# A change to a kernel

A Trainium2 kernel in raw Bass. Each change is traced through the code before it is run; then its result is given, and at the end why.

## The inputs

From the reference program:

~~~python
kernel_name = 'mk_hybrid_d1_jaxref_r8_59cd37'
~~~

The reference program's inputs, by name, type and shape:

~~~text
L0_attn_a_resid: float32 [16, 256, 128]
L0_attn_a_norm_w: float32 [128]
L0_attn_a_skip_w: float32 [256, 128]
L0_attn_a_in_w: float32 [256, 128]
L0_attn_a_conv_w: float32 [256, 1, 4]
L0_attn_a_conv_b: float32 [256]
L0_attn_a_wd1: float32 [64, 256]
L0_attn_a_wd2: float32 [256, 64]
L0_attn_a_wd2_b: float32 [256]
L0_attn_a_wb: float32 [16, 256]
L0_attn_a_wc: float32 [16, 256]
L0_attn_a_A_log: float32 [256, 16]
L0_attn_a_W_D: float32 [256]
L0_attn_a_out_w: float32 [128, 256]
L0_attn_b_W: float32 [400, 128]
L0_ffn_wqkv: float32 [2, 128, 1536]
L0_ffn_q_scale: float32 [2, 64]
L0_ffn_k_scale: float32 [2, 64]
L0_ffn_wo: float32 [2, 512, 128]
L0_ffn_ln_g: float32 [2, 128]
L0_ffn_ln_b: float32 [2, 128]
L0_ffn_w1: float32 [2, 128, 682]
L0_ffn_b1: float32 [2, 682]
L0_ffn_w2: float32 [2, 341, 128]
L0_ffn_b2: float32 [2, 128]
~~~

## The kernel

This version passes the check below. Parts that the changes do not touch are left out, as marked.

~~~python
from contextlib import ExitStack
import concourse.bass as bass
from concourse import mybir
P = 128
F32 = mybir.dt.float32
BF16 = mybir.dt.bfloat16
ALU = mybir.AluOpType
ACT = mybir.ActivationFunctionType
AX = mybir.AxisListType
NSEQ, L, D = 16, 256, 128
T = L // P
E, NS, DD, CONV = 256, 16, 64, 4
EC = E // P
GN = 2
NG = NS // GN
H, DH, W = 8, 64, 64
INNER = H * DH
HID = int(D * 4 * 2 / 3)
HC = (HID + P - 1) // P
HR = [min(P, HID - c * P) for c in range(HC)]
PH, PS = 16, 8
PG = PH // 4
LN_EPS = 1e-5
AHEAD = 2
LN_PARTS = 2
LN_PART = NSEQ // LN_PARTS
CALLS = 2
class Stream:
    def __init__(self, sem, steps):
        self.sem, self.steps = sem, steps
        self.index = {s: n for n, s in enumerate(steps)}
        assert len(self.index) == len(steps)
        self.at = 0
        self.credit = AHEAD * len(steps)
    def __call__(self, i, step):
        return (i + (AHEAD - 1)) * len(self.steps) + (self.index[step] + 1)
    def all(self, i):
        return (i + AHEAD) * len(self.steps)
    def done(self, step):
        assert self.steps[self.at % len(self.steps)] == step, (self.steps[self.at % len(self.steps)], step)
        self.at += 1
        return self.sem, 1
class Stages:
    def __init__(self, new_sem, name, order, stages):
        self.order = order.split()
        self.stage = {s: n for n, st in enumerate(stages) for s in st.split()}
        self.streams = [Stream(new_sem(f"{name}_{n}"), mine) if mine else None for n, mine in
                        enumerate([[s for s in self.order if self.stage[s] == n] for n in range(len(stages))])]
    def at(self, i, step):
        stream = self.streams[self.stage[step]]
        return stream.sem, stream(i, step)
    def done(self, step):
        return self.streams[self.stage[step]].done(step)
def run_windows(eng, stages, step, count):
    n = 1 + max(stages.stage.values())
    def window(k, parity, live):
        for s in stages.order:
            lag = stages.stage[s]
            if lag in live:
                step(s, k - lag, (parity - lag) % 2)
    odd = (count - n + 1) % 2
    for k in range(1, n + odd):
        window(k, k % 2, range(min(k, n)))
    with eng.Fori(0, (count - n + 1) // 2) as p:
        for b in range(2):
            window(2 * p + (n + odd + b), (n + odd + b) % 2, range(n))
    for k in range(count + 1, count + n):
        window(k, k % 2, range(k - count, n))
F_STAGES = [
# ... lines 70 to 74 left out
F_ORDER = {
# ... lines 76 to 81 left out
P_STAGES = [
# ... lines 83 to 89 left out
P_ORDER = {
# ... lines 91 to 93 left out
    "pe": "bc00 s00 OT0 bc01 s01 OT1 bc02 s02 xT bc03 g s03 bc10 pT00 s10 o00 pT01 s11 o01 pT02 hgT bc11 s12 pT03 v "
        "bc12 s13 o02 o03 pT10 bc13 q0 pT11 o10 q1 pT12 o11 k0 pT13 o12 k1 o13",
    "act": "e00 ab00 e01 ab01 e02 xTe p00 ab02 abs e03 ab03 p01 exp ln ab10 p02 e10 ab11 p03 e11 ab12 e12 p10 "
        "ab13 p11 e13 qc0 p12 qc1 p13",
    "pool": "x"}
M_STAGES = [
    "sq me rr xr xT xTe xe skip gate xs u bc ue hi r1 mid mid2 lo z abs exp ln pos delta xx dx",
    "bc0 a0 c0 bx0 h0 hc0 y0 bc1 a1 c1 bx1 h1 hc1 y1 bc2 a2 c2 bx2 h2 hc2 y2 bc3 a3 c3 bx3 h3 hc3 y3 bc4 "
    "a4 c4 bx4 h4 hc4 y4 bc5 a5 c5 bx5 h5 hc5 y5 bc6 a6 c6 bx6 h6 hc6 y6 bc7 a7 c7 bx7 h7 hc7 y7",
    "ys yg out x"]
M_ORDER = {
    "dve": "ys bx0 xr h0 bx1 yg h1 bx2 x h2 bx3 h3 bx4 h4 bx5 ue h5 bx6 h6 bx7 hi h7 pos r1 mid2 delta mid lo",
    "pe": "bc0 bc1 xT bc2 xe bc3 out skip y0 bc4 u bc5 y1 bc6 y2 z y3 bc7 bc y4 y5 y6 y7",
    "act": "sq a0 c0 a1 c1 xTe a2 c2 a3 xs gate c3 a4 c4 a5 a6 c5 abs exp c6 a7 ln c7",
    "pool": "me rr hc0 hc1 hc2 hc3 hc4 hc5 hc6 xx hc7 dx"}
def run_layers(eng, stages, step, count):
    n = 1 + max(stages.stage.values())
    assert n == 3 and count % 2 == 0
    def window(k, parity, live, layer_of):
        for s in stages.order:
            lag = stages.stage[s]
            if lag in live:
                layer = layer_of(lag)
                step(s, layer, k - lag - layer * count, (parity - lag) % 2)
    for k in (1, 2):
        window(k, k % 2, range(k), lambda lag: 0)
    for layer in range(2):
        with eng.Fori(0, (count - 2) // 2) as p:
            for b in (1, 0):
                window(2 * p + (layer * count + 4 - b), b, range(n), lambda lag: layer)
        if layer == 0:
            for k in (count + 1, count + 2):
                window(k, k % 2, range(n), lambda lag: int(k - lag > count))
    for k in (2 * count + 1, 2 * count + 2):
        window(k, k % 2, range(k - 2 * count, n), lambda lag: 1)
def build(nc, ins, out):
    with ExitStack() as ctx:
        def sb(name, shape, dt=F32):
            return ctx.enter_context(nc.sbuf_tensor(name, shape, dt))
        m_ctx = ExitStack()
        def m_sb(name, shape, dt=F32):
            return m_ctx.enter_context(nc.sbuf_tensor(name, shape, dt))
        def sem(name):
            return ctx.enter_context(nc.semaphore(name))
        bank = [ctx.enter_context(nc.psum_tensor(f"bank{n}", [P, 512], F32)) for n in range(2)]
        pair = [ctx.enter_context(nc.psum_tensor(f"pair{n}", [P, 1024], F32)) for n in range(3)]
        X = sb("X", [P, NSEQ, L])
        Z = sb("Z", [P, NSEQ, L])
        ident = sb("ident", [P, P])
        identb = sb("identb", [P, P], BF16)
        sel = sb("sel", [96, 32, P], BF16)
# ... lines 145 to 159 left out
        const_set = sem("const_set")
        stored = sem("stored")
        consts = [(ident[:], "ident"), (identb[:], "identb"), (sel[:], "sel"), (band[:], "band"), (tri[:], "tri"),
                  (shift[:], "shift"), (carry[:], "carry")]
        mw = dict(
            in_w=sb("m_in_w", [P, E]), skip_w=sb("m_skip_w", [P, E]), wd1=sb("m_wd1", [P, EC, DD]),
            wbc=sb("m_wbc", [P, EC, 2 * NS]), wd2=sb("m_wd2", [DD, E]), out_w=sb("m_out_w", [P, EC, D]),
            norm_w=sb("m_norm_w", [P, 1]), conv_b=sb("m_conv_b", [P, EC]),
            wd2_b=sb("m_wd2_b", [P, EC]), A_log=sb("m_A_log", [P, EC, NS]), W_D=sb("m_W_D", [P, EC]))
        consts += [(t[:], "m_" + n) for n, t in mw.items()]
        m_A = sb("m_A", [P, EC, NS])
        m_a = sb("m_a", [P, 2, GN, EC, L])
        pe_m, act_m, dve_m, pool_m = (Stages(sem, "m_" + e, M_ORDER[e], M_STAGES) for e in ("pe", "act", "dve", "pool"))
        ln_stats, ln_z = sem("ln_stats"), sem("ln_z")
        ln_moments, ln_var, ln_centred, ln_rstd = (sem("ln_" + n) for n in ("moments", "var", "centred", "rstd"))
# ... lines 175 to 198 left out
        m_inc = m_sb("m_inc", [P, CONV, E])
        m_xT = m_sb("m_xT", [P, CONV - 1 + L])
        m_sq = m_sb("m_sq", [P, T, P])
        m_ss = m_sb("m_ss", [P, T])
        m_rr = m_sb("m_rr", [P, T])
        m_xr = m_sb("m_xr", [P, T, P])
        m_xs = m_sb("m_xs", [P, 2, EC, L])
        m_gate = m_sb("m_gate", [P, 2, EC, L])
        m_u = m_sb("m_u", [DD, L])
        m_r = m_sb("m_r", [32, 2, L])
        m_mid = m_sb("m_mid", [32, L], BF16)
        m_bc = m_sb("m_bc", [96, 2, L], BF16)
        m_t = m_sb("m_t", [P, 3, EC, L])
        m_pos = m_sb("m_pos", [P, EC, L])
        m_delta = m_sb("m_delta", [P, 2, EC, L])
        m_dx = m_sb("m_dx", [P, 2, EC, L])
        m_xx = m_sb("m_xx", [P, 2, L])
        m_bx = m_sb("m_bx", [P, 2, GN, EC, L])
        m_h = m_sb("m_h", [P, 2, GN, EC, L])
        m_c = m_sb("m_c", [P, 2, GN, L])
        m_hc = m_sb("m_hc", [P, 2, GN, EC, L])
        m_y = m_sb("m_y", [P, EC, L])
        m_yg = m_sb("m_yg", [P, EC, L])
        m_ctx.close()
# ... lines 223 to 268 left out
        def credit(eng, *streams):
            for s in streams:
                for t in s.streams if isinstance(s, Stages) else [s]:
                    if t:
                        eng.sem_inc(t.sem, t.credit)
        def half(t, k):
            return t[:, 512 * k:512 * k + 512]
        m_xe_ps = half(pair[0], 0).rearrange("p (c l) -> p c l", c=EC)
        m_sk_ps = half(pair[0], 1).rearrange("p (c l) -> p c l", c=EC)
        m_xT_ps = bank[0][:, 0:L]
        m_u_ps = bank[0][0:DD, 0:L]
        m_bc_ps = bank[0][0:2 * NS, L:2 * L]
        m_y_ps = bank[1][:].rearrange("p (c l) -> p c l", c=EC)
        def m_bcast(g, k):
            return half(pair[1 + g % 2], k).rearrange("p (n l) -> p n l", n=GN)
        def seq(t, i):
            return t[:, i - 1, :]
        def tiles(ap):
            return ap.rearrange("p (t d) -> p t d", t=T)
        def m_before(stages, i, step, g, back):
            return stages.at(i if g >= back else i - 1, f"{step}{(g - back) % NG}")
        M_LAST = NG - 1
        def m_pe(pe, s, i, b):
            k, g = s.rstrip("0123456789"), int("0" + s[len(s.rstrip("0123456789")):])
            if s == "xT":
                pe.wait_ge(*dve_m.at(i, "xr"))
                pe.wait_ge(*dve_m.at(i - 1, "lo"))
                for t in range(T):
                    mm = nc.tensor.transpose(m_xT_ps[:, t * P:t * P + P], m_xr[:, t, :], ident[:])
            elif s == "xe" or s == "skip":
                pe.wait_ge(*act_m.at(i, "xTe"))
                if s == "xe":
                    pe.wait_ge(const_set, 15)
                    pe.wait_ge(*dve_m.at(i - 1, "pos"))
                    for c in range(EC):
                        for j in range(CONV):
                            mm = nc.tensor.matmul(m_xe_ps[:, c, :], m_inc[:, j, c * P:c * P + P], m_xT[:, j:j + L],
                                                  start=j == 0, stop=j == CONV - 1)
                else:
                    pe.wait_ge(*act_m.at(i - 1, "gate"))
                    for c in range(EC):
                        mm = nc.tensor.matmul(m_sk_ps[:, c, :], mw["skip_w"][:, c * P:c * P + P], m_xT[:, CONV - 1:],
                                              start=True, stop=True)
            elif s == "u" or s == "bc":
                pe.wait_ge(*act_m.at(i, "xs"))
                o, w = (m_u_ps, mw["wd1"]) if s == "u" else (m_bc_ps, mw["wbc"])
                for c in range(EC):
                    mm = nc.tensor.matmul(o, w[:, c, :], m_xs[:, b, c, :], start=c == 0, stop=c == EC - 1)
            elif s == "z":
                pe.wait_ge(*dve_m.at(i, "ue"))
                pe.wait_ge(*act_m.at(i, "xs"))
                for c in range(EC):
                    mm = nc.tensor.matmul(m_xe_ps[:, c, :], mw["wd2"][:, c * P:c * P + P], m_u[:], start=True, stop=True)
            elif k == "bc":
                pe.wait_ge(*dve_m.at(i, "lo"))
                pe.wait_ge(*m_before(dve_m, i, "bx", g, 2))
                pe.wait_ge(*m_before(act_m, i, "c", g, 2))
                for c in range(2):
                    for n in range(GN):
                        mm = nc.tensor.matmul(m_bcast(g, c)[:, n, :], sel[:, c * NS + g * GN + n, :], m_bc[:, b, :],
                                              start=True, stop=True)
            elif k == "y":
                pe.wait_ge(*pool_m.at(i, f"hc{g}"))
                if g == 0:
                    pe.wait_ge(*dve_m.at(i - 1, "x"))
                for n in range(GN):
                    mm = nc.tensor.matmul(bank[1][:], ident[:], m_hc[:, g % 2, n].rearrange("p c l -> p (c l)"),
                                          start=g == 0 and n == 0, stop=g == NG - 1 and n == GN - 1)
            elif s == "out":
                pe.wait_ge(*dve_m.at(i, "yg"))
                for t in range(T):
                    for c in range(EC):
                        mm = nc.tensor.matmul(bank[1][:, t * P:t * P + P], m_yg[:, c, t * P:t * P + P],
                                              mw["out_w"][:, c, :], start=c == 0, stop=c == EC - 1)
            mm.then_inc(*pe_m.done(s))
        def m_act(act, s, i, b, z_at):
            k, g = s.rstrip("0123456789"), int("0" + s[len(s.rstrip("0123456789")):])
            if s == "sq":
                act.wait_ge(*pool_m.at(i - 1, "me"))
                for t in range(T):
                    op = nc.scalar.activation(m_sq[:, t, :], tiles(seq(Z, z_at))[:, t, :], ACT.Square,
                                              accum_out=m_ss[:, t:t + 1])
            elif s == "xTe":
                act.wait_ge(*pe_m.at(i, "xT"))
                act.wait_ge(*pe_m.at(i - 1, "skip"))
                op = nc.scalar.activation(m_xT[:, CONV - 1:], m_xT_ps, ACT.Copy, scale=mw["norm_w"][:])
            elif s == "gate":
                act.wait_ge(*pe_m.at(i, "skip"))
                act.wait_ge(*dve_m.at(i - 2, "yg"))
                op = nc.scalar.activation(m_gate[:, b], m_sk_ps, ACT.Silu)
                nc.scalar.preload_act_table_set("natural_log_exp_and_others")
            elif s == "xs":
                act.wait_ge(*pe_m.at(i, "xe"))
                act.wait_ge(*dve_m.at(i - 2, "ys"))
                for c in range(EC):
                    op = nc.scalar.activation(m_xs[:, b, c, :], m_xe_ps[:, c, :], ACT.Silu, bias=mw["conv_b"][:, c:c + 1])
            elif s == "abs":
                act.wait_ge(*pe_m.at(i, "z"))
                for c in range(EC):
                    op = nc.scalar.activation(m_t[:, 0, c, :], m_xe_ps[:, c, :], ACT.Abs, bias=mw["wd2_b"][:, c:c + 1])
            elif s == "exp":
                act.wait_ge(*act_m.at(i, "abs"))
                op = nc.scalar.activation(m_t[:, 1], m_t[:, 0], ACT.Exp, scale=-1.0)
            elif s == "ln":
                act.wait_ge(*act_m.at(i, "exp"))
                act.wait_ge(*dve_m.at(i - 1, "delta"))
                op = nc.scalar.activation(m_t[:, 2], m_t[:, 1], ACT.Ln, bias=ones[:, 0:1])
            elif k == "a":
                act.wait_ge(const_set, 14)
                act.wait_ge(*dve_m.at(i, "delta"))
                act.wait_ge(*m_before(dve_m, i, "h", g, 2))
                for n in range(GN):
                    for c in range(EC):
                        op = nc.scalar.activation(m_a[:, g % 2, n, c, 1:L], m_delta[:, b, c, 1:L], ACT.Exp,
                                                  scale=m_A[:, c, g * GN + n:g * GN + n + 1])
            elif k == "c":
                act.wait_ge(*pe_m.at(i, f"bc{g}"))
                act.wait_ge(*m_before(pool_m, i, "hc", g, 2))
                op = nc.scalar.activation(m_c[:, g % 2], m_bcast(g, 1), ACT.Copy)
            op.then_inc(*act_m.done(s))
        def m_dve(dve, s, i, b, z_at):
            k, g = s.rstrip("0123456789"), int("0" + s[len(s.rstrip("0123456789")):])
            if s == "xr":
                dve.wait_ge(*pool_m.at(i, "rr"))
                dve.wait_ge(*pe_m.at(i - 1, "xT"))
                for t in range(T):
                    op = nc.vector.tensor_scalar(m_xr[:, t, :], tiles(seq(Z, z_at))[:, t, :], m_rr[:, t:t + 1],
                                                 float(D) ** 0.5, ALU.mult, ALU.mult)
            elif s == "ue":
                dve.wait_ge(*pe_m.at(i, "u"))
                dve.wait_ge(*pe_m.at(i - 1, "z"))
                op = nc.vector.tensor_copy(m_u[:], m_u_ps)
            elif s == "hi":
                dve.wait_ge(*pe_m.at(i, "bc"))
                dve.wait_ge(*pe_m.at(i - 2, f"bc{M_LAST}"))
                op = nc.vector.tensor_copy(m_bc[0:32, b], m_bc_ps)
            elif s == "r1":
                dve.wait_ge(*dve_m.at(i, "hi"))
                op = nc.vector.tensor_tensor(m_r[:, 0], m_bc_ps, m_bc[0:32, b], ALU.subtract)
            elif s == "mid":
                dve.wait_ge(*dve_m.at(i, "r1"))
                op = nc.vector.tensor_copy(m_mid[:], m_r[:, 0])
            elif s == "mid2":
                dve.wait_ge(*dve_m.at(i, "r1"))
                op = nc.vector.tensor_copy(m_bc[32:64, b], m_r[:, 0])
            elif s == "lo":
                dve.wait_ge(*dve_m.at(i, "mid"))
                op = nc.vector.tensor_tensor(m_bc[64:96, b], m_r[:, 0], m_mid[:], ALU.subtract)
            elif s == "pos":
                dve.wait_ge(*act_m.at(i, "abs"))
                for c in range(EC):
                    op = nc.vector.tensor_scalar(m_pos[:, c, :], m_xe_ps[:, c, :], mw["wd2_b"][:, c:c + 1], 0.0,
                                                 ALU.add, ALU.max)
            elif s == "delta":
                dve.wait_ge(*dve_m.at(i, "pos"))
                dve.wait_ge(*act_m.at(i, "ln"))
                dve.wait_ge(*act_m.at(i - 2, f"a{M_LAST}"))
                op = nc.vector.tensor_tensor(m_delta[:, b], m_pos[:], m_t[:, 2], ALU.add)
            elif k == "bx":
                dve.wait_ge(*pe_m.at(i, f"bc{g}"))
                dve.wait_ge(*pool_m.at(i, "dx"))
                dve.wait_ge(*m_before(dve_m, i, "h", g, 2))
                op = nc.vector.tensor_tensor(m_bx[:, g % 2], m_dx[:, b].unsqueeze(1).broadcast_to([P, GN, EC, L]),
                                             m_bcast(g, 0).unsqueeze(2).broadcast_to([P, GN, EC, L]), ALU.mult)
            elif k == "h":
                dve.wait_ge(*dve_m.at(i, f"bx{g}"))
                dve.wait_ge(*act_m.at(i, f"a{g}"))
                dve.wait_ge(*m_before(pool_m, i, "hc", g, 2))
                flat = "p n c l -> p (n c l)"
                op = nc.vector.tensor_tensor_scan(m_h[:, g % 2].rearrange(flat), m_a[:, g % 2].rearrange(flat),
                                                  m_bx[:, g % 2].rearrange(flat), 0.0, ALU.mult, ALU.add)
            elif s == "ys":
                dve.wait_ge(*pe_m.at(i, f"y{M_LAST}"))
                for c in range(EC):
                    op = nc.vector.scalar_tensor_tensor(out=m_y[:, c, :], in0=m_xs[:, b, c, :], scalar=mw["W_D"][:, c:c + 1],
                                                        in1=m_y_ps[:, c, :], op0=ALU.mult, op1=ALU.add)
            elif s == "yg":
                dve.wait_ge(*dve_m.at(i, "ys"))
                dve.wait_ge(*pe_m.at(i - 1, "out"))
                op = nc.vector.tensor_tensor(m_yg[:], m_y[:], m_gate[:, b], ALU.mult)
            elif s == "x":
                dve.wait_ge(*pe_m.at(i, "out"))
                dve.wait_ge(*pool_m.at(i, "xx"))
                op = nc.vector.tensor_tensor(seq(X, z_at), m_xx[:, b], bank[1][:, 0:L], ALU.add)
            op.then_inc(*dve_m.done(s))
        def m_pool(pool, s, i, b, z_at):
            k, g = s.rstrip("0123456789"), int("0" + s[len(s.rstrip("0123456789")):])
            if s == "me":
                pool.wait_ge(*act_m.at(i, "sq"))
                pool.wait_ge(*dve_m.at(i - 1, "xr"))
                op = nc.gpsimd.tensor_tensor(m_rr[:], m_ss[:], eps_sum[:], ALU.add)
            elif s == "rr":
                pool.wait_ge(*pool_m.at(i, "me"))
                op = nc.gpsimd.tensor_tensor(m_rr[:], m_rr[:], mhalf[:, 0:T], ALU.pow)
            elif s == "xx":
                pool.wait_ge(*dve_m.at(i - 2, "x"))
                op = nc.gpsimd.tensor_tensor(m_xx[:, b], seq(X, z_at), seq(Z, z_at), ALU.add)
            elif s == "dx":
                pool.wait_ge(*dve_m.at(i, "delta"))
                pool.wait_ge(*dve_m.at(i - 2, f"bx{M_LAST}"))
                op = nc.gpsimd.tensor_tensor(m_dx[:, b], m_delta[:, b], m_xs[:, b], ALU.mult)
            elif k == "hc":
                pool.wait_ge(*dve_m.at(i, f"h{g}"))
                pool.wait_ge(*act_m.at(i, f"c{g}"))
                pool.wait_ge(*m_before(pe_m, i, "y", g, 2))
                for n in range(GN):
                    op = nc.gpsimd.tensor_tensor(m_hc[:, g % 2, n], m_h[:, g % 2, n],
                                                 m_c[:, g % 2, n].unsqueeze(1).broadcast_to([P, EC, L]), ALU.mult)
            op.then_inc(*pool_m.done(s))
        def ln_dve(dve, k, ready):
            dve.wait_ge(*ready)
            for i in range(NSEQ):
                for t in range(T):
                    op = nc.vector.bn_stats(lst[:, i, t, :], tiles(X[:, i, :])[:, t, :])
                op.then_inc(ln_stats, 1)
            for half_ in range(LN_PARTS):
                dve.wait_ge(ln_stats, k * NSEQ + (half_ + 1) * LN_PART)
                for i in range(half_ * LN_PART, (half_ + 1) * LN_PART):
                    for t in range(T):
                        op = nc.vector.bn_aggr(lmv[:, i, t, :], lst[:, i, t, :])
                op.then_inc(ln_moments, 1)
            for half_ in range(LN_PARTS):
                q = slice(half_ * LN_PART, (half_ + 1) * LN_PART)
                x, z = (v[:, q, :].rearrange("p i (t d) -> p (i t) d", t=T) for v in (X, Z))
                wide = [P, LN_PART * T, D]
                dve.wait_ge(ln_moments, k * LN_PARTS + half_ + 1)
                nc.vector.tensor_tensor(z, x, lmv[:, q, :, 0].rearrange("p i t -> p (i t)").unsqueeze(2)
                                        .broadcast_to(wide), ALU.subtract).then_inc(ln_centred, 1)
                dve.wait_ge(ln_centred, k * LN_PARTS + half_ + 1)
                dve.wait_ge(ln_rstd, k * LN_PARTS + half_ + 1)
                nc.vector.tensor_tensor(z, z, lrs[:, q, :].rearrange("p i t -> p (i t)").unsqueeze(2)
                                        .broadcast_to(wide), ALU.mult).then_inc(ln_z, LN_PART)
        def ln_pool(pool, k):
            for half_ in range(LN_PARTS):
                q = slice(half_ * LN_PART, (half_ + 1) * LN_PART)
                pool.wait_ge(ln_moments, k * LN_PARTS + half_ + 1)
                nc.gpsimd.tensor_tensor(lve[:, q, :], lmv[:, q, :, 1], eps[:].rearrange("p (i t) -> p i t", t=T),
                                        ALU.add).then_inc(ln_var, 1)
                pool.wait_ge(ln_var, k * LN_PARTS + half_ + 1)
                nc.gpsimd.tensor_tensor(lrs[:, q, :].rearrange("p i t -> p (i t)"),
                                        lve[:, q, :].rearrange("p i t -> p (i t)"),
                                        mhalf[:, 0:LN_PART * T], ALU.pow).then_inc(ln_rstd, 1)
        QK = pair[0][:].rearrange("p (x h d) -> p (x h) d", x=2, h=H)
        SC = pair[1][:].rearrange("p (j k) -> p j k", j=4)
        PT_PS = half(pair[2], 0)
        O_PS = half(pair[2], 1)
        KEYS = [(0, P), (P - W, L)]
        def slot(h):
            return (h % 2) * 2 + (h // 2) % 2
        def part_before(t, g):
            return (f"{t}{g - 1}" if g else f"{t - 1}1", 0) if (t, g) != (0, 0) else ("11", 1)
        def f_pe(pe, s, i, b, n):
# ... lines 521 to 526 left out
            elif k == "qk":
                t, = a
                pe.wait_ge(*dve_f.at(i, "hT"))
                pe.wait_ge(*(dve_f.at(i, "kn0") if t else dve_f.at(i - 1, "kn1")))
                if t == 0:
                    pe.wait_ge(f_first_loaded, 16 * len(f_first) * n)
# ... lines 533 to 542 left out
            elif k == "T":
                t, x = a
                pe.wait_ge(*dve_f.at(i, f"qs{t}"))
                pe.wait_ge(*act_f.at(i, "ve1" if (t, x) == (0, 0) else f"Te{t}0" if x else "Te01"))
                for c in range(4):
                    h = x * H + 2 * c
# ... lines 549 to 564 left out
            elif k == "pT":
# ... lines 566 to 569 left out
                else:
                    n, back = part_before(t, g)
                    pe.wait_ge(*(dve_f.at(i - back, f"pe{n}1") if n[0] == "1" else act_f.at(i - back, f"pe{n}0")))
                for j in range(4):
                    mm = nc.tensor.transpose(PT_PS[:, j * P:j * P + P], f_p[:, t, j, y * P:y * P + P], ident[:])
# ... lines 575 to 585 left out
            elif k == "oT":
                t, = a
                pe.wait_ge(*dve_f.at(i, f"on{t}1"))
                pe.wait_ge(*(act_f.at(i, "oe0") if t else dve_f.at(i - 1, "z2")))
                for c in range(4):
                    mm = nc.tensor.transpose(bank[1][:, c * P:c * P + P],
# ... lines 592 to 623 left out
        def f_act(act, s, i, b):
            k, a = s.rstrip("0123456789"), [int(x) for x in s[len(s.rstrip("0123456789")):]]
            if k == "sq":
                t, = a
                act.wait_ge(*pe_f.at(i, f"qk{t}"))
                act.wait_ge(*(dve_f.at(i, "ss0") if t else dve_f.at(i - 1, "ss1")))
                op = nc.scalar.activation(f_sq[:], pair[0][:], ACT.Square)
            elif k == "ve":
# ... lines 632 to 635 left out
            elif k == "Te":
# ... lines 637 to 639 left out
                T_PS = bank[0][:].rearrange("p (c k) -> p c k", c=4)
# ... lines 641 to 647 left out
            elif k == "p":
                t, g = a
                k0, k1 = KEYS[t]
                act.wait_ge(*dve_f.at(i, f"nm{t}{g}"))
                act.wait_ge(*(pe_f.at(i, f"pT{t}0{t}") if g else pe_f.at(i - 1, f"pT{t}1{t}")))
                for j in range(4):
                    op = nc.scalar.activation(f_p[:, t, j, k0:k1], SC[:, j, k0:k1], ACT.Exp, bias=f_nm[:, g, j:j + 1])
# ... lines 655 to 813 left out
        def p_head(g, j):
            return 4 * g + j
        def p_place(g, j):
            return 2 * (g // 2) + j % 2, 2 * (g % 2) + j // 2
        OT_PS = bank[1][:].rearrange("p (g q) -> p g q", g=PG)
        O_HEADS = bank[0][:].rearrange("p (h d) -> p h d", h=PH)
        def p_before(stages, i, step, t, g, back):
            n = PG * t + g - back
            return stages.at(i if n >= 0 else i - 1, f"{step}{n % (T * PG) // PG}{n % PG}")
        P_LAST = f"{T - 1}{PG - 1}"
        def p_pe(pe, s, i, b):
# ... lines 825 to 887 left out
            elif k == "OT":
                t, = a
                pe.wait_ge(*dve_p.at(i, "ot1"))
                pe.wait_ge(*(dve_p.at(i, "y0") if t else dve_p.at(i, "ot0")))
                for g in range(PG):
                    mm = nc.tensor.transpose(bank[0][:, g * P:g * P + P], p_oT[:, t, g, :], ident[:])
            mm.then_inc(*pe_p.done(s))
        def p_act(act, s, i, b):
            k, a = s.rstrip("0123456789"), [int(x) for x in s[len(s.rstrip("0123456789")):]]
            if s == "xTe":
                act.wait_ge(*pe_p.at(i, "xT"))
                act.wait_ge(*pe_p.at(i - 1, "v"))
                act.wait_ge(*pe_p.at(i - 1, "k1"))
# ... lines 901 to 904 left out
            elif s == "exp":
                act.wait_ge(*act_p.at(i, "abs"))
                op = nc.scalar.activation(p_t[:, 1], p_t[:, 0], ACT.Exp, scale=-1.0)
            elif s == "ln":
                act.wait_ge(*act_p.at(i, "exp"))
                act.wait_ge(*dve_p.at(i - 1, "lg"))
                op = nc.scalar.activation(p_t[:, 2], p_t[:, 1], ACT.Ln, bias=ones[0:PH, 0:1])
# ... lines 912 to 919 left out
            elif k == "e":
                t, g = a
                n = P * (t + 1)
                act.wait_ge(*pe_p.at(i, f"bc{t}{g}"))
                act.wait_ge(*dve_p.at(i, "he"))
                act.wait_ge(*p_before(dve_p, i, "u", t, g, 2))
# ... lines 926 to 945 left out
        def p_dve(dve, s, i, b, z_at):
            k, a = s.rstrip("0123456789"), [int(x) for x in s[len(s.rstrip("0123456789")):]]
            if s == "zc":
                dve.wait_ge(ln_z, 3 * NSEQ)
                dve.wait_ge(*pe_p.at(i - 1, "xT"))
                op = nc.vector.tensor_scalar(p_zc[:], seq(Z, z_at), 1.0, None, ALU.mult)
            elif s == "min":
                dve.wait_ge(*act_p.at(i, "abs"))
                dve.wait_ge(*dve_p.at(i - 1, "hg"))
                op = nc.vector.tensor_scalar(p_t[:, 3], bank[0][0:PH, 0:L], 0.0, None, ALU.min)
            elif s == "lg":
                dve.wait_ge(*act_p.at(i, "ln"))
                dve.wait_ge(*dve_p.at(i, "min"))
                op = nc.vector.tensor_tensor(p_t[:, 4], p_t[:, 3], p_t[:, 2], ALU.subtract)
# ... lines 960 to 966 left out
            elif s == "hi":
                dve.wait_ge(*dve_p.at(i, "hg"))
                dve.wait_ge(*pe_p.at(i - 2, "bc" + P_LAST))
                op = nc.vector.tensor_copy(p_g3[0:PH, b], p_hg[:])
            elif s == "r1":
                dve.wait_ge(*dve_p.at(i, "hi"))
                op = nc.vector.tensor_tensor(p_t[:, 4], p_hg[:], p_g3[0:PH, b], ALU.subtract)
            elif s == "mid":
                dve.wait_ge(*dve_p.at(i, "r1"))
                op = nc.vector.tensor_copy(p_mid[:], p_t[:, 4])
            elif s == "mid2":
                dve.wait_ge(*dve_p.at(i, "r1"))
                op = nc.vector.tensor_copy(p_g3[32:32 + PH, b], p_t[:, 4])
            elif s == "lo":
                dve.wait_ge(*dve_p.at(i, "mid"))
                op = nc.vector.tensor_tensor(p_g3[64:64 + PH, b], p_t[:, 4], p_mid[:], ALU.subtract)
            elif s == "he":
# ... lines 984 to 1036 left out
        def p_pool(pool, s, i, b, x_at):
            pool.wait_ge(*dve_p.at(i, "y1"))
            nc.gpsimd.tensor_tensor(seq(X, x_at), seq(X, x_at), p_y[:].rearrange("p t h d -> p (t h d)"),
                                    ALU.add).then_inc(*pool_p.done(s))
        block = ctx.enter_context(nc.Block())
        @block.sync
# ... lines 1043 to 1065 left out
        NC = len(consts)
        @block.tensor
        def _(pe):
            credit(pe, pe_m, pe_f, pe_p)
            pe.wait_ge(loaded, 16 * NC)
            run_windows(pe, pe_m, lambda s, i, b: m_pe(pe, s, i, b), NSEQ)
            for call in range(CALLS):
                if call:
                    run_windows(pe, pe_p, lambda s, i, b: p_pe(pe, s, i, b), NSEQ)
                run_layers(pe, pe_f, lambda s, layer, at, b: f_pe(pe, s, (2 * call + layer) * NSEQ + at, b,
                                                                  2 * call + layer + 1), NSEQ)
        @block.scalar
        def _(act):
            credit(act, act_m, act_f, act_p)
            act.wait_ge(loaded, 16 * NC)
            act.wait_ge(const_set, 12)
            nc.scalar.activation(m_A[:], mw["A_log"][:], ACT.Exp).then_inc(const_set, 1)
            act.wait_ge(ln_z, NSEQ)
            run_windows(act, act_m, lambda s, i, b: m_act(act, s, i, b, i), NSEQ)
            for call in range(CALLS):
                if call:
                    act.wait_ge(zeroed, 4)
                    nc.scalar.preload_act_table_set("natural_log_exp_and_others")
                    run_windows(act, act_p, lambda s, i, b: p_act(act, s, i, b), NSEQ)
                act.wait_ge(zeroed, 6 if call else 2)
                run_layers(act, act_f, lambda s, layer, at, b: f_act(act, s, (2 * call + layer) * NSEQ + at, b), NSEQ)
        @block.vector
        def _(dve):
            credit(dve, dve_m, dve_f, dve_p)
            ln_dve(dve, 0, (x_loaded, 16 * NSEQ))
            dve.wait_ge(loaded, 16 * NC)
            dve.wait_ge(const_set, 13)
            nc.vector.tensor_scalar(m_A[:], m_A[:], -1.0, None, ALU.mult).then_inc(const_set, 1)
            nc.vector.tensor_tensor(m_inc[:], m_taps[:], mw["in_w"][:].unsqueeze(1).broadcast_to([P, CONV, E]),
                                    ALU.mult).then_inc(const_set, 1)
            run_windows(dve, dve_m, lambda s, i, b: m_dve(dve, s, i, b, i), NSEQ)
            ln_dve(dve, 1, dve_m.at(NSEQ, "x"))
            for call in range(CALLS):
                if call:
                    run_windows(dve, dve_p, lambda s, i, b: p_dve(dve, s, i, b, i), NSEQ)
                    ln_dve(dve, 3, pool_p.at(NSEQ, "x"))
                dve.wait_ge(ln_z, (2 + 2 * call) * NSEQ)
# ... lines 1108 to 1110 left out
                for half_ in range(LN_PARTS):
                    q = slice(half_ * LN_PART, (half_ + 1) * LN_PART)
                    nc.vector.tensor_tensor(X[:, q, :], X[:, q, :], Z[:, q, :], ALU.add).then_inc(x_done, LN_PART)
                if call == 0:
                    ln_dve(dve, 2, (x_done, NSEQ))
        @block.gpsimd
        def _(pool):
            credit(pool, pool_m, pool_f, pool_p)
            nc.gpsimd.memset(ones[:], 1.0).then_inc(const_set, 1)
            nc.gpsimd.memset(mhalf[:], -0.5).then_inc(const_set, 1)
            nc.gpsimd.memset(m_xT[:, 0:CONV - 1], 0.0).then_inc(const_set, 1)
            nc.gpsimd.memset(m_a[:, :, :, :, 0:1], 0.0).then_inc(const_set, 1)
            nc.gpsimd.memset(f_hT[:, 0:1], 0.0).then_inc(const_set, 1)
            nc.gpsimd.memset(f_v[:, :, :, :, DH:DH + 1].rearrange("p b t h d -> p (b t) h d"), 1.0).then_inc(const_set, 1)
            nc.gpsimd.memset(f_p[:], 0.0).then_inc(const_set, 1)
            nc.gpsimd.memset(p_v[:, :, :, :, 0:PS + 1].rearrange("p b t h d -> p (b t) h d"), 1.0).then_inc(const_set, 1)
            nc.gpsimd.memset(p_v[:, :, :, :, PS + 1:].rearrange("p b t h d -> p (b t) h d"), 0.0).then_inc(const_set, 1)
            nc.gpsimd.memset(p_g3[:], 0.0).then_inc(const_set, 1)
            nc.gpsimd.memset(eps[:], LN_EPS).then_inc(const_set, 1)
            nc.gpsimd.memset(eps_sum[:], LN_EPS * D).then_inc(const_set, 1)
            pool.wait_ge(const_set, 12)
            ln_pool(pool, 0)
            run_windows(pool, pool_m, lambda s, i, b: m_pool(pool, s, i, b, i), NSEQ)
            ln_pool(pool, 1)
            for call in range(CALLS):
                if call:
                    run_windows(pool, pool_p, lambda s, i, b: p_pool(pool, s, i, b, i), NSEQ)
                    ln_pool(pool, 3)
                pool.wait_ge(*(pool_p.at(NSEQ, "x") if call else dve_m.at(NSEQ, "x")))
                for b in range(2):
                    nc.gpsimd.memset(f_qT[:, b], 0.0).then_inc(zeroed, 1)
# ... lines 1142 to 1150 left out
    sel = np.zeros((96, 32, P), np.float32)
# ... lines 1152 to 1175 left out
def lay_out(np, a):
    def chunks(w):
        return w.reshape(-1, P, w.shape[-1]).transpose(1, 0, 2)
    def col(v):
        return v.reshape(-1, P).T
    m, f = "L0_attn_a_", "L0_ffn_"
    out = {"x": a[m + "resid"]}
    out["m_in_w"] = a[m + "in_w"].T
    out["m_skip_w"] = a[m + "skip_w"].T
    out["m_wd1"] = chunks(a[m + "wd1"].T)
    out["m_wbc"] = chunks(np.concatenate([a[m + "wb"], a[m + "wc"]], 0).T)
    out["m_wd2"] = a[m + "wd2"].T
    out["m_out_w"] = chunks(a[m + "out_w"].T)
    out["m_norm_w"] = a[m + "norm_w"][:, None]
    out["m_taps"] = np.broadcast_to(a[m + "conv_w"][:, 0, :].T[None], (P, CONV, E))
    out["m_conv_b"] = col(a[m + "conv_b"])
    out["m_wd2_b"] = col(a[m + "wd2_b"])
    out["m_A_log"] = chunks(a[m + "A_log"])
    out["m_W_D"] = col(a[m + "W_D"])
    w = a["L0_attn_b_W"]
    qk = np.zeros((P, 2, PG, P), w.dtype)
    for x in range(2):
        for h in range(PH):
# ... lines 1199 to 1217 left out
def kernel(**inputs):
# ... lines 1219 to 1226 left out
    for name, v in arrays.items():
        v = np.ascontiguousarray(v)
        feeds[f"in_{name}"] = v
        ins[name] = nc.dram_tensor(f"in_{name}", v.shape, mb.dt.from_np(v.dtype), kind="ExternalInput").ap()
    out = nc.dram_tensor("out_x", (NSEQ, L, D), F32, kind="ExternalOutput").ap()
# ... lines 1232 to 1235 left out
~~~

## The check

Each version is built for the chip and then run in the instruction-level simulator with its race detector on. The run must end, and the outputs must be finite and agree with the reference within bounds. A version can fail by a data race, a semaphore race, a deadlock, NaN or inf, wrong values, a read of memory that it has not written, or a refusal by the build. The simulator fills memory that was never written with NaN and refuses most reads of bytes that still belong to an earlier tile.

## Change 1, to the kernel above

~~~diff
--- before.py
+++ after.py
@@ -97,14 +97,14 @@
         "ab13 p11 e13 qc0 p12 qc1 p13",
     "pool": "x"}
 M_STAGES = [
-    "sq me rr xr xT xTe xe skip gate xs u bc ue hi r1 mid mid2 lo z abs exp ln pos delta xx dx",
-    "bc0 a0 c0 bx0 h0 hc0 y0 bc1 a1 c1 bx1 h1 hc1 y1 bc2 a2 c2 bx2 h2 hc2 y2 bc3 a3 c3 bx3 h3 hc3 y3 bc4 "
-    "a4 c4 bx4 h4 hc4 y4 bc5 a5 c5 bx5 h5 hc5 y5 bc6 a6 c6 bx6 h6 hc6 y6 bc7 a7 c7 bx7 h7 hc7 y7",
+    "sq me rr xr xT xTe xe xs skip gate u bc ue hi r1 mid2 mid lo z abs exp ln delta xx dx",
+    "bB0 bC0 a0 c0 bx0 h0 hc0 y0 bB1 bC1 a1 c1 bx1 h1 hc1 y1 bB2 bC2 a2 c2 bx2 h2 hc2 y2 bB3 bC3 a3 c3 bx3 h3 hc3 y3 "
+    "bB4 bC4 a4 c4 bx4 h4 hc4 y4 bB5 bC5 a5 c5 bx5 h5 hc5 y5 bB6 bC6 a6 c6 bx6 h6 hc6 y6 bB7 bC7 a7 c7 bx7 h7 hc7 y7",
     "ys yg out x"]
 M_ORDER = {
-    "dve": "ys bx0 xr h0 bx1 yg h1 bx2 x h2 bx3 h3 bx4 h4 bx5 ue h5 bx6 h6 bx7 hi h7 pos r1 mid2 delta mid lo",
-    "pe": "bc0 bc1 xT bc2 xe bc3 out skip y0 bc4 u bc5 y1 bc6 y2 z y3 bc7 bc y4 y5 y6 y7",
-    "act": "sq a0 c0 a1 c1 xTe a2 c2 a3 xs gate c3 a4 c4 a5 a6 c5 abs exp c6 a7 ln c7",
+    "dve": "ys bx0 xr h0 bx1 yg h1 bx2 x h2 bx3 h3 bx4 h4 bx5 ue h5 bx6 h6 r1 bx7 h7 lo delta",
+    "pe": "bB0 bC0 bB1 xT bC1 bB2 xe bC2 bB3 out y0 skip bC3 bB4 u bc bC4 bB5 y1 bC5 bB6 y2 z y3 bC6 bB7 bC7 y4 y5 y6 y7",
+    "act": "sq a0 c0 a1 c1 xTe a2 c2 a3 xs gate c3 a4 c4 hi a5 a6 c5 abs exp c6 mid2 mid a7 ln c7",
     "pool": "me rr hc0 hc1 hc2 hc3 hc4 hc5 hc6 xx hc7 dx"}
 def run_layers(eng, stages, step, count):
     n = 1 + max(stages.stage.values())
@@ -163,9 +163,9 @@
                   (shift[:], "shift"), (carry[:], "carry")]
         mw = dict(
             in_w=sb("m_in_w", [P, E]), skip_w=sb("m_skip_w", [P, E]), wd1=sb("m_wd1", [P, EC, DD]),
-            wbc=sb("m_wbc", [P, EC, 2 * NS]), wd2=sb("m_wd2", [DD, E]), out_w=sb("m_out_w", [P, EC, D]),
+            wbc=sb("m_wbc", [P, EC, 2 * NS]), wd2=sb("m_wd2", [DD + 1, E]), out_w=sb("m_out_w", [P, EC, D]),
             norm_w=sb("m_norm_w", [P, 1]), conv_b=sb("m_conv_b", [P, EC]),
-            wd2_b=sb("m_wd2_b", [P, EC]), A_log=sb("m_A_log", [P, EC, NS]), W_D=sb("m_W_D", [P, EC]))
+            A_log=sb("m_A_log", [P, EC, NS]), W_D=sb("m_W_D", [P, EC]))
         consts += [(t[:], "m_" + n) for n, t in mw.items()]
         m_A = sb("m_A", [P, EC, NS])
         m_a = sb("m_a", [P, 2, GN, EC, L])
@@ -204,16 +204,14 @@
         m_xr = m_sb("m_xr", [P, T, P])
         m_xs = m_sb("m_xs", [P, 2, EC, L])
         m_gate = m_sb("m_gate", [P, 2, EC, L])
-        m_u = m_sb("m_u", [DD, L])
-        m_r = m_sb("m_r", [32, 2, L])
+        m_u = m_sb("m_u", [DD + 1, L])
+        m_r = m_sb("m_r", [32, L])
         m_mid = m_sb("m_mid", [32, L], BF16)
         m_bc = m_sb("m_bc", [96, 2, L], BF16)
         m_t = m_sb("m_t", [P, 3, EC, L])
-        m_pos = m_sb("m_pos", [P, EC, L])
         m_delta = m_sb("m_delta", [P, 2, EC, L])
         m_dx = m_sb("m_dx", [P, 2, EC, L])
         m_xx = m_sb("m_xx", [P, 2, L])
-        m_bx = m_sb("m_bx", [P, 2, GN, EC, L])
         m_h = m_sb("m_h", [P, 2, GN, EC, L])
         m_c = m_sb("m_c", [P, 2, GN, L])
         m_hc = m_sb("m_hc", [P, 2, GN, EC, L])
@@ -273,14 +271,14 @@
                         eng.sem_inc(t.sem, t.credit)
         def half(t, k):
             return t[:, 512 * k:512 * k + 512]
-        m_xe_ps = half(pair[0], 0).rearrange("p (c l) -> p c l", c=EC)
-        m_sk_ps = half(pair[0], 1).rearrange("p (c l) -> p c l", c=EC)
+        m_x_ps = half(pair[0], 0).rearrange("p (c l) -> p c l", c=EC)
         m_xT_ps = bank[0][:, 0:L]
         m_u_ps = bank[0][0:DD, 0:L]
         m_bc_ps = bank[0][0:2 * NS, L:2 * L]
         m_y_ps = bank[1][:].rearrange("p (c l) -> p c l", c=EC)
+        m_bx_ps = pair[2][:].rearrange("p (n c l) -> p n c l", n=GN, c=EC)
         def m_bcast(g, k):
-            return half(pair[1 + g % 2], k).rearrange("p (n l) -> p n l", n=GN)
+            return (half(pair[0], 1) if k else half(pair[1], g % 2)).rearrange("p (n l) -> p n l", n=GN)
         def seq(t, i):
             return t[:, i - 1, :]
         def tiles(ap):
@@ -295,38 +293,37 @@
                 pe.wait_ge(*dve_m.at(i - 1, "lo"))
                 for t in range(T):
                     mm = nc.tensor.transpose(m_xT_ps[:, t * P:t * P + P], m_xr[:, t, :], ident[:])
-            elif s == "xe" or s == "skip":
+            elif s == "xe":
                 pe.wait_ge(*act_m.at(i, "xTe"))
-                if s == "xe":
-                    pe.wait_ge(const_set, 15)
-                    pe.wait_ge(*dve_m.at(i - 1, "pos"))
-                    for c in range(EC):
-                        for j in range(CONV):
-                            mm = nc.tensor.matmul(m_xe_ps[:, c, :], m_inc[:, j, c * P:c * P + P], m_xT[:, j:j + L],
-                                                  start=j == 0, stop=j == CONV - 1)
-                else:
-                    pe.wait_ge(*act_m.at(i - 1, "gate"))
-                    for c in range(EC):
-                        mm = nc.tensor.matmul(m_sk_ps[:, c, :], mw["skip_w"][:, c * P:c * P + P], m_xT[:, CONV - 1:],
-                                              start=True, stop=True)
+                pe.wait_ge(const_set, 15)
+                pe.wait_ge(*dve_m.at(i - 1, "delta"))
+                for c in range(EC):
+                    for j in range(CONV):
+                        mm = nc.tensor.matmul(m_x_ps[:, c, :], m_inc[:, j, c * P:c * P + P], m_xT[:, j:j + L],
+                                              start=j == 0, stop=j == CONV - 1)
+            elif s == "skip":
+                pe.wait_ge(*act_m.at(i, "xs"))
+                for c in range(EC):
+                    mm = nc.tensor.matmul(m_x_ps[:, c, :], mw["skip_w"][:, c * P:c * P + P], m_xT[:, CONV - 1:],
+                                          start=True, stop=True)
             elif s == "u" or s == "bc":
                 pe.wait_ge(*act_m.at(i, "xs"))
                 o, w = (m_u_ps, mw["wd1"]) if s == "u" else (m_bc_ps, mw["wbc"])
                 for c in range(EC):
                     mm = nc.tensor.matmul(o, w[:, c, :], m_xs[:, b, c, :], start=c == 0, stop=c == EC - 1)
             elif s == "z":
+                pe.wait_ge(const_set, 16)
                 pe.wait_ge(*dve_m.at(i, "ue"))
-                pe.wait_ge(*act_m.at(i, "xs"))
+                pe.wait_ge(*act_m.at(i, "gate"))
                 for c in range(EC):
-                    mm = nc.tensor.matmul(m_xe_ps[:, c, :], mw["wd2"][:, c * P:c * P + P], m_u[:], start=True, stop=True)
-            elif k == "bc":
+                    mm = nc.tensor.matmul(m_x_ps[:, c, :], mw["wd2"][:, c * P:c * P + P], m_u[:], start=True, stop=True)
+            elif k == "bB" or k == "bC":
                 pe.wait_ge(*dve_m.at(i, "lo"))
-                pe.wait_ge(*m_before(dve_m, i, "bx", g, 2))
-                pe.wait_ge(*m_before(act_m, i, "c", g, 2))
-                for c in range(2):
-                    for n in range(GN):
-                        mm = nc.tensor.matmul(m_bcast(g, c)[:, n, :], sel[:, c * NS + g * GN + n, :], m_bc[:, b, :],
-                                              start=True, stop=True)
+                pe.wait_ge(*(m_before(dve_m, i, "bx", g, 2) if k == "bB" else m_before(act_m, i, "c", g, 1)))
+                c = "BC".index(k[1])
+                for n in range(GN):
+                    mm = nc.tensor.matmul(m_bcast(g, c)[:, n, :], sel[:, c * NS + g * GN + n, :], m_bc[:, b, :],
+                                          start=True, stop=True)
             elif k == "y":
                 pe.wait_ge(*pool_m.at(i, f"hc{g}"))
                 if g == 0:
@@ -355,17 +352,27 @@
             elif s == "gate":
                 act.wait_ge(*pe_m.at(i, "skip"))
                 act.wait_ge(*dve_m.at(i - 2, "yg"))
-                op = nc.scalar.activation(m_gate[:, b], m_sk_ps, ACT.Silu)
+                op = nc.scalar.activation(m_gate[:, b], m_x_ps, ACT.Silu)
                 nc.scalar.preload_act_table_set("natural_log_exp_and_others")
             elif s == "xs":
                 act.wait_ge(*pe_m.at(i, "xe"))
                 act.wait_ge(*dve_m.at(i - 2, "ys"))
                 for c in range(EC):
-                    op = nc.scalar.activation(m_xs[:, b, c, :], m_xe_ps[:, c, :], ACT.Silu, bias=mw["conv_b"][:, c:c + 1])
+                    op = nc.scalar.activation(m_xs[:, b, c, :], m_x_ps[:, c, :], ACT.Silu, bias=mw["conv_b"][:, c:c + 1])
+            elif s == "hi":
+                act.wait_ge(*pe_m.at(i, "bc"))
+                act.wait_ge(*pe_m.at(i - 2, f"bB{M_LAST}"))
+                act.wait_ge(*pe_m.at(i - 2, f"bC{M_LAST}"))
+                op = nc.scalar.activation(m_bc[0:32, b], m_bc_ps, ACT.Copy)
+            elif s == "mid2":
+                act.wait_ge(*dve_m.at(i, "r1"))
+                op = nc.scalar.activation(m_bc[32:64, b], m_r[:], ACT.Copy)
+            elif s == "mid":
+                act.wait_ge(*dve_m.at(i - 1, "lo"))
+                op = nc.scalar.activation(m_mid[:], m_r[:], ACT.Copy)
             elif s == "abs":
                 act.wait_ge(*pe_m.at(i, "z"))
-                for c in range(EC):
-                    op = nc.scalar.activation(m_t[:, 0, c, :], m_xe_ps[:, c, :], ACT.Abs, bias=mw["wd2_b"][:, c:c + 1])
+                op = nc.scalar.activation(m_t[:, 0], m_x_ps, ACT.Abs)
             elif s == "exp":
                 act.wait_ge(*act_m.at(i, "abs"))
                 op = nc.scalar.activation(m_t[:, 1], m_t[:, 0], ACT.Exp, scale=-1.0)
@@ -382,7 +389,7 @@
                         op = nc.scalar.activation(m_a[:, g % 2, n, c, 1:L], m_delta[:, b, c, 1:L], ACT.Exp,
                                                   scale=m_A[:, c, g * GN + n:g * GN + n + 1])
             elif k == "c":
-                act.wait_ge(*pe_m.at(i, f"bc{g}"))
+                act.wait_ge(*pe_m.at(i, f"bC{g}"))
                 act.wait_ge(*m_before(pool_m, i, "hc", g, 2))
                 op = nc.scalar.activation(m_c[:, g % 2], m_bcast(g, 1), ACT.Copy)
             op.then_inc(*act_m.done(s))
@@ -397,38 +404,25 @@
             elif s == "ue":
                 dve.wait_ge(*pe_m.at(i, "u"))
                 dve.wait_ge(*pe_m.at(i - 1, "z"))
-                op = nc.vector.tensor_copy(m_u[:], m_u_ps)
-            elif s == "hi":
-                dve.wait_ge(*pe_m.at(i, "bc"))
-                dve.wait_ge(*pe_m.at(i - 2, f"bc{M_LAST}"))
-                op = nc.vector.tensor_copy(m_bc[0:32, b], m_bc_ps)
+                op = nc.vector.tensor_copy(m_u[0:DD], m_u_ps)
             elif s == "r1":
-                dve.wait_ge(*dve_m.at(i, "hi"))
-                op = nc.vector.tensor_tensor(m_r[:, 0], m_bc_ps, m_bc[0:32, b], ALU.subtract)
-            elif s == "mid":
-                dve.wait_ge(*dve_m.at(i, "r1"))
-                op = nc.vector.tensor_copy(m_mid[:], m_r[:, 0])
-            elif s == "mid2":
-                dve.wait_ge(*dve_m.at(i, "r1"))
-                op = nc.vector.tensor_copy(m_bc[32:64, b], m_r[:, 0])
+                dve.wait_ge(*act_m.at(i, "hi"))
+                dve.wait_ge(*act_m.at(i - 1, "mid"))
+                op = nc.vector.tensor_tensor(m_r[:], m_bc_ps, m_bc[0:32, b], ALU.subtract)
             elif s == "lo":
-                dve.wait_ge(*dve_m.at(i, "mid"))
-                op = nc.vector.tensor_tensor(m_bc[64:96, b], m_r[:, 0], m_mid[:], ALU.subtract)
-            elif s == "pos":
-                dve.wait_ge(*act_m.at(i, "abs"))
-                for c in range(EC):
-                    op = nc.vector.tensor_scalar(m_pos[:, c, :], m_xe_ps[:, c, :], mw["wd2_b"][:, c:c + 1], 0.0,
-                                                 ALU.add, ALU.max)
+                dve.wait_ge(*act_m.at(i, "mid2"))
+                dve.wait_ge(*act_m.at(i, "mid"))
+                op = nc.vector.tensor_tensor(m_bc[64:96, b], m_r[:], m_mid[:], ALU.subtract)
             elif s == "delta":
-                dve.wait_ge(*dve_m.at(i, "pos"))
                 dve.wait_ge(*act_m.at(i, "ln"))
                 dve.wait_ge(*act_m.at(i - 2, f"a{M_LAST}"))
-                op = nc.vector.tensor_tensor(m_delta[:, b], m_pos[:], m_t[:, 2], ALU.add)
+                op = nc.vector.scalar_tensor_tensor(out=m_delta[:, b], in0=m_x_ps, scalar=0.0, in1=m_t[:, 2],
+                                                    op0=ALU.max, op1=ALU.add)
             elif k == "bx":
-                dve.wait_ge(*pe_m.at(i, f"bc{g}"))
+                dve.wait_ge(*pe_m.at(i, f"bB{g}"))
                 dve.wait_ge(*pool_m.at(i, "dx"))
-                dve.wait_ge(*m_before(dve_m, i, "h", g, 2))
-                op = nc.vector.tensor_tensor(m_bx[:, g % 2], m_dx[:, b].unsqueeze(1).broadcast_to([P, GN, EC, L]),
+                dve.wait_ge(*m_before(dve_m, i, "h", g, 1))
+                op = nc.vector.tensor_tensor(m_bx_ps, m_dx[:, b].unsqueeze(1).broadcast_to([P, GN, EC, L]),
                                              m_bcast(g, 0).unsqueeze(2).broadcast_to([P, GN, EC, L]), ALU.mult)
             elif k == "h":
                 dve.wait_ge(*dve_m.at(i, f"bx{g}"))
@@ -436,7 +430,7 @@
                 dve.wait_ge(*m_before(pool_m, i, "hc", g, 2))
                 flat = "p n c l -> p (n c l)"
                 op = nc.vector.tensor_tensor_scan(m_h[:, g % 2].rearrange(flat), m_a[:, g % 2].rearrange(flat),
-                                                  m_bx[:, g % 2].rearrange(flat), 0.0, ALU.mult, ALU.add)
+                                                  pair[2][:], 0.0, ALU.mult, ALU.add)
             elif s == "ys":
                 dve.wait_ge(*pe_m.at(i, f"y{M_LAST}"))
                 for c in range(EC):
@@ -1098,6 +1092,7 @@
             nc.vector.tensor_scalar(m_A[:], m_A[:], -1.0, None, ALU.mult).then_inc(const_set, 1)
             nc.vector.tensor_tensor(m_inc[:], m_taps[:], mw["in_w"][:].unsqueeze(1).broadcast_to([P, CONV, E]),
                                     ALU.mult).then_inc(const_set, 1)
+            nc.vector.memset(m_u[DD:DD + 1, :], 1.0).then_inc(const_set, 1)
             run_windows(dve, dve_m, lambda s, i, b: m_dve(dve, s, i, b, i), NSEQ)
             ln_dve(dve, 1, dve_m.at(NSEQ, "x"))
             for call in range(CALLS):
@@ -1184,12 +1179,11 @@
     out["m_skip_w"] = a[m + "skip_w"].T
     out["m_wd1"] = chunks(a[m + "wd1"].T)
     out["m_wbc"] = chunks(np.concatenate([a[m + "wb"], a[m + "wc"]], 0).T)
-    out["m_wd2"] = a[m + "wd2"].T
+    out["m_wd2"] = np.concatenate([a[m + "wd2"].T, a[m + "wd2_b"][None]], 0)
     out["m_out_w"] = chunks(a[m + "out_w"].T)
     out["m_norm_w"] = a[m + "norm_w"][:, None]
     out["m_taps"] = np.broadcast_to(a[m + "conv_w"][:, 0, :].T[None], (P, CONV, E))
     out["m_conv_b"] = col(a[m + "conv_b"])
-    out["m_wd2_b"] = col(a[m + "wd2_b"])
     out["m_A_log"] = chunks(a[m + "A_log"])
     out["m_W_D"] = col(a[m + "W_D"])
     w = a["L0_attn_b_W"]
~~~

### Trace

1. The hunks, in order.
- `M_STAGES`, `M_ORDER`: `bc{g}` splits into `bB{g}`, `bC{g}`; `pos` goes; `hi mid2 mid` move from DVE to ACT; PE issues `bc` right after `u`.
- `mw`: `wd2` becomes [65, 256]; `wd2_b` goes, so `NC` drops by one.
- SBUF: `m_u` [65, 256], `m_r` [32, 256]; `m_pos`, `m_bx` go.
- PSUM: `m_x_ps` (pair[0] half 0) serves `xe`, `skip`, `z`; C broadcasts use pair[0] half 1; B broadcasts use pair[1] half `g % 2`; `m_bx_ps` is pair[2].
- `m_pe`: new waits for `xe`, `skip`, `z`, `bB`, `bC`.
- `m_act`: new `hi`, `mid2`, `mid`; `abs` loses its bias; `c` waits on `bC`.
- `m_dve`: `ue` writes `m_u[0:DD]`; `r1`, `lo`, `delta` change waits; `bx` writes PSUM; `h` reads `pair[2][:]`.
- DVE block: a memset of `m_u[DD:DD + 1, :]` increments `const_set`.
- `lay_out`: the bias becomes row 64 of `m_wd2`.

2. Windows. Stage 0 of sequence i runs in window i, stage 1 in window i+1, stage 2 in window i+2. Each stream starts with `AHEAD * len(steps)` credit, so waits on i−1 and i−2 pass at once for i = 1. DVE stage 0 is `xr ue r1 lo delta` (credit 10): `dve_m.at(1, "ue")` is 2·5+2 = 12, `at(0, "delta")` is 5+5 = 10, `at(16, "delta")` is 17·5+5 = 90. Each step name in the four orders has a stage and a branch.

3. `const_set`. Pool gives 12, the ACT Exp 13; DVE waits for 13 and then adds 14 (negation), 15 (`m_inc`), 16 (new memset). Can `xe`'s `pe.wait_ge(const_set, 15)` be met by the memset in place of `m_inc`? All three increments ride on DVE instructions, and the Trainium skill, "PSUM — Partial Sum Buffer", gives the VectorE queue as strict FIFO with attached increments firing on completion. The increments are a single engine's sequence, so 14, 15 and 16 each name one instruction. `z` waits for 16, which orders the row of ones before the matmul reads `m_u[:]`.

4. The bank `m_x_ps`, accesses in order: `xe` W, `xs` R, `skip` W, `gate` R, `z` W, `abs` R, `delta` R, next `xe` W. The waits are `pe_m.at(i, "xe")`, `act_m.at(i, "xs")`, `pe_m.at(i, "skip")`, `act_m.at(i, "gate")`, `pe_m.at(i, "z")`. `delta` waits on `ln`, which waits on `exp`, which waits on `abs`. The next `xe` waits on `dve_m.at(i - 1, "delta")`. In `xe`, chunk 0 finishes its four matmuls before chunk 1 starts, so the groups do not interleave. This bank is fully chained.

5. C broadcast, now a single bank. `bC{g}` waits on `m_before(act_m, i, "c", g, 1)`: for g = 0 this is `c7` of i−1, for g = 4 it is `c3` of i. `c{g}` waits on `bC{g}`. The `m_pe` wait on `c` g−2 is replaced by a stricter one. B keeps two banks with `bx` g−2. `hi` waits on both `bB7` and `bC7` of i−2 before rewriting `m_bc[0:32, b]`; `mid2` follows `r1`, which follows `hi`; `lo` follows `mid2`.

6. pair[2]. `bx{g}` waits on `h` g−1 (for g = 0, `h7` of i−1), and `h{g}` waits on `bx{g}`. The shape [128, 2, 2, 256] is 1024 fp32, both banks. `bx` has one PSUM input (`m_bcast(g, 0)`) and writes fp32; `h` has one PSUM input; `delta` has one PSUM input, `m_x_ps`. The flat order n c l of `pair[2][:]` matches `m_a`. Only DVE touches pair[2] in this phase. Its hand-over to the later phases lies partly in lines left out.

7. `m_r`, `m_mid`. `r1` waits on `hi` of i and `mid` of i−1; `mid2` precedes `mid` on ACT, so its read of `m_r` is done. The read of `m_r` by `lo` i−1: `hi` i follows PE `bc` i, which follows `xT` i, which waited on `dve_m.at(i - 1, "lo")`. For `mid`, the direct wait on `r1` is gone; it waits only on `lo` of i−1. It sits directly behind `mid2`, whose `act.wait_ge(*dve_m.at(i, "r1"))` holds the ACT stream, so `mid` also starts after `r1` completes.

8. bank[0]. It holds `m_xT_ps` and `m_u_ps` in columns 0:256 and `m_bc_ps` in columns 256:512, partitions 0:32. `ue` reads partitions 0:64, which includes quadrant 0. Before the change, PE ran `u … z … bc`, and `z` waited on `dve_m.at(i, "ue")`, so `bc` wrote the bank only after `ue` had read it. `hi` was on DVE itself. Is that order kept? The new PE order is `bB4 u bc bC4`. The branch `s == "u" or s == "bc"` waits only on `act_m.at(i, "xs")`. `z`, with its wait on `ue`, now comes later.

9. Window 1, stage 0 only: PE runs `xT xe skip u bc z`, DVE runs `xr ue r1 lo delta`, ACT runs `sq xTe xs gate hi abs …`. When `u` completes, DVE, idle since `xr`, starts `tensor_copy(m_u[0:DD], m_u_ps)`. PE already has the two `bc` matmuls behind `u` with their wait met, and they write bank[0], partitions 0:32. `ue` waits on `u` i and `z` i−1 only. Nothing orders the PE write against the DVE read. Then `hi` on ACT waits on `bc` i and on `bB7`, `bC7` of i−2, none of which follows `ue` i, so an ACT read and a DVE read of bank[0] quadrant 0 are also unordered. The columns are disjoint, but the Trainium skill, "PSUM — Partial Sum Buffer", states that two engines on one bank and quadrant collide at disjoint columns too, read against read included. In a middle window and in window 16 the same three steps carry the same waits: `ue` follows `bx5`, `hi` follows `c4`, with no edge between `ue` and `bc` or `hi`. This is an unordered bank conflict from the first sequence on.

10. Deadlock. Window 1: `z` needs `ue` and `gate`, both earlier on their engines; `abs` follows; `r1` needs `hi`; `mid2` needs `r1`; `lo` needs `mid`; `delta` needs `ln`. Steady window: `bB4` needs `bx2`, `u` needs `xs`, `c4` needs `bC4`, which needs `c3`; `hi` follows `c4` and needs `bc`; `bB6` needs `bx4`; `z` needs `ue`, after `bx5`; `bC6` needs `c5`; `bB7` needs `bx5`; `r1` sits before `bx7` and needs only `hi`; `a7` needs `h5`. No cycle appears.

11. Values. Row 64 of `wd2` times the row of ones adds the bias, so max(z, 0) + ln(1 + exp(−|z|)) is unchanged. The contraction is 65 partitions on both operands. `ue` does not touch row 64. The lines left out between the `m_sb` tiles and `credit` hold later tiles whose aliasing cannot be formed here.

12. Weighing. The semaphore counts, values and wait graph close. The one fault found is bank[0]: `bc` and `hi` against `ue`, unordered on every schedule and met in window 1. The bytes are disjoint, so the outcome depends on the check counting bank conflicts, which it lists among data races. The forecast is a data race.

Verdict before the run: it fails with a data race (chance of passing: 22 in 100).

### Result

The version failed with a data race.

~~~text
PsumBankConflict: PSUM bank conflict (core 0): DVE READ(bank0) and the earlier PE WRITE(bank0) both use PSUM bank 0, partitions 0-31, and nothing orders them: the earlier instruction is PE instruction #16 and engine DVE is only synchronized with PE instructions through #14.
Prior Instruction I-196 :  PE Matmult out=[dt.float32@bank0_set+256:[[512, 32], [1, 256]]] in=[dt.float32@m_xs_set+768:[[1024, 128], [1, 256]], dt.float32@m_wbc_set+32:[[64, 128], [1, 32]]] start_tensor_calc=False stop_tensor_calc=True tile_size=(128, 32) tile_position=(0, 0)  update:S[m_pe_0]++1
Current Instruction I-9471 : DVE TensorCopy wait:S[m_pe_0]>=12 out=[dt.float32@m_u_set:[[256, 64], [1, 256]]] in=[dt.float32@bank0_set:[[512, 64], [1, 256]]]  update:S[m_dve_0]++1
~~~

## Trying a fix

Steps 8 and 9 name this fault: PE instruction #16 is `bc` writing bank 0, the `TensorCopy` is `ue`, and DVE knows PE only through #14, `u`. `bc` must wait for `ue`; `ue` must precede `bx5`, since `bB5` follows `bc`.

~~~diff
--- before.py
+++ after.py
@@ -103,5 +103,5 @@
     "ys yg out x"]
 M_ORDER = {
-    "dve": "ys bx0 xr h0 bx1 yg h1 bx2 x h2 bx3 h3 bx4 h4 bx5 ue h5 bx6 h6 r1 bx7 h7 lo delta",
+    "dve": "ys bx0 xr h0 bx1 yg h1 bx2 x h2 bx3 h3 bx4 h4 ue bx5 h5 bx6 h6 r1 bx7 h7 lo delta",
     "pe": "bB0 bC0 bB1 xT bC1 bB2 xe bC2 bB3 out y0 skip bC3 bB4 u bc bC4 bB5 y1 bC5 bB6 y2 z y3 bC6 bB7 bC7 y4 y5 y6 y7",
     "act": "sq a0 c0 a1 c1 xTe a2 c2 a3 xs gate c3 a4 c4 hi a5 a6 c5 abs exp c6 mid2 mid a7 ln c7",
@@ -309,4 +309,6 @@
             elif s == "u" or s == "bc":
                 pe.wait_ge(*act_m.at(i, "xs"))
+                if s == "bc":
+                    pe.wait_ge(*dve_m.at(i, "ue"))
                 o, w = (m_u_ps, mw["wd1"]) if s == "u" else (m_bc_ps, mw["wbc"])
                 for c in range(EC):
~~~

The new wait orders `bc` behind `ue`, and `hi` waits for `bc`, so both conflicts on bank 0 close. The risk is deadlock: `ue` now follows `h4`, which needs `bx4`, `a4` and `hc2`; their PE producers `bB4`, `bC3` and `y0` precede `bc`. No cycle appears, and no stream count changes. The other banks are chained in the printed lines. Left-out tiles and later phases remain the main uncertainty. Chance of passing: 83 in 100.

The patched version passed the check.

The run confirms that the wait and the earlier `ue` pass the check (the patched version was not run on a chip). They cure the fault: `bc` follows `ue`, and `hi` follows `bc`. In window 1 the overlap of `bc` with `ue` is given up; from window 2 on, where `bc` came before `ue`, their order is reversed. "`bc` must wait for `ue`" is too strong: `ue` waiting for `bc`, with `hi` waiting for `ue`, would order the same accesses. With `bc` as the one that waits, moving it directly behind `bB5` on PE would also avoid the cycle. Neither was run. The two hunks were not tested apart.

## Why change 1 failed

The rule is in the Trainium skill, "PSUM — Partial Sum Buffer": two engines that access one bank and quadrant at the same time collide even at disjoint columns. Before the change, `z` with its wait on `dve_m.at(i, "ue")` stood ahead of `bc` in the PE order, and `hi` ran on DVE itself. By that page a chip would raise `PSUM_COLLISION`, with possibly wrong reads, if the two accesses overlap (not run).

The trace in hindsight. One clause of step 9 is false: from window 2 to window 16, `ue` does have an edge from `bc` in the failing version. There `ue` follows `bx5`, which waits on `bB5`, and PE issues `bB5` after `bc`, so the `bc` write is complete before `ue` reads. In window 1 no stage 1 step runs, and that pair is unordered; `hi` against `ue` is unordered in the later windows too. Step 12 also says that the check lists bank conflicts among data races; the printed check names only a data race. Steps 8 and 9, for window 1, decided it. The message settles the doubt of step 12: the check counts a conflict at disjoint columns. The second pair of step 9, `hi` against `ue`, is not in the message; in the patched version it is ordered through `bc`. Steps 6 and 11 left the hand-over of pair[2] and the aliasing of later tiles to left-out lines; the passing run reported no fault there.

To carry over. When an engine's order is changed or a PSUM access moves to another engine, check for each PSUM bank and quadrant that every two accesses by different engines, reads included, are still ordered; the wait of a step that stood between them may have been what kept them apart, and disjoint columns do not separate them. Before adding the missing wait, check that the step waited for does not itself depend on a later step of the waiting engine's order.
